# A change to a kernel

A Trainium2 kernel in raw Bass. Each change is traced through the code before it is run; then its result is given, and at the end why.

## The inputs

The reference program's inputs, by name, type and shape:

~~~text
x: float32 [4, 512, 512]
ctx_512: float32 [4, 512, 128]
L0_attn_Wq: float32 [512, 1024]
L0_attn_Wk: float32 [512, 1024]
L0_attn_Wv: float32 [512, 2048]
L0_attn_Wg: float32 [512, 2048]
L0_attn_Ws: float32 [512, 1024]
L0_attn_Wo: float32 [2048, 512]
L0_attn_g_norm_weight: float32 [128]
L0_ffn_gate_w: float32 [1408, 512]
L0_ffn_up_w: float32 [1408, 512]
L0_ffn_down_w: float32 [512, 1408]
L0_ffn_gate_s: float32 [1408]
L0_ffn_up_s: float32 [1408]
L0_ffn_down_s: float32 [512]
~~~

## The kernel

This version passes the check below. Parts that the changes do not touch are left out, as marked.

~~~python
import math
import concourse.bass as bass
from concourse import mybir
from contextlib import ExitStack
F32 = mybir.dt.float32
F32R = mybir.dt.float32r
ALU = mybir.AluOpType
ACT = mybir.ActivationFunctionType
AX = mybir.AxisListType
P = 128
B = 4
T = 512
D = 512
KT = D // P
TT = T // P
# ... lines 16 to 18 left out
PAIRS = 8
DK = 64
DV = 128
NSTEP = PAIRS * B
QK_SCALE = DK ** -0.5
CLAMP = 32.0
PROJ = 7
S, K, VG, Q = 0, 1, 2, 6
QH = 32
KVH = 8
DH = 16
X_SCALE = DH ** -0.5
ROWS = 64
# ... lines 32 to 37 stand in the diff
    if isinstance(value, int) and value <= 0:
        return
    eng.wait_ge(sem, value)
def mm3(pe, out, w, x, start, stop):
    (w_hi, w_lo), (x_hi, x_lo) = w, x
    pe.matmul(out, w_lo, x_hi, start=start, stop=False)
    pe.matmul(out, w_hi, x_lo, start=False, stop=False)
    return pe.matmul(out, w_hi, x_hi, start=False, stop=stop)
class Norm:
    def __init__(self, ctx, nc, name, acc, slots):
# ... lines 48 to 50 left out
        self.rstd = ctx.enter_context(nc.sbuf_tensor(name + "_rstd", [P, slots, TT], F32))
# ... lines 52 to 69 left out
    def statistics(self, b, slot, tiles=range(TT)):
# ... lines 71 to 78 left out
    def inverse_deviation(self, pool, slot, turn):
        nc = self.nc
        pool.wait_ge(self.mv_ready, turn + 1)
        nc.gpsimd.tensor_tensor(self.rstd[:, slot, :], self.mv[:, slot, :, 1], self.eps[:, :], ALU.add)\
            .then_inc(self.var_ready, 1)
        pool.wait_ge(self.var_ready, turn + 1)
        nc.gpsimd.tensor_tensor(self.rstd[:, slot, :], self.rstd[:, slot, :], self.minus_half[:, :], ALU.pow)\
            .then_inc(self.rstd_ready, 1)
# ... lines 87 to 97 left out
    def apply(self, engine, b, slot, turn, tiles=range(TT), on=None):
# ... lines 99 to 104 left out
def layer_program(nc, x, ctx_in, Wq, Wk, Wv, Wg, Ws, Wo, gw, gate_w, up_w, down_w, gate_s, up_s, down_s, out,
                  acc, ident, norm):
    with ExitStack() as ctx:
        place = {}
        def sb(name, shape, dt=F32):
            place[name] = (nc.sbuf_base + 31) // 32 * 32
            return ctx.enter_context(nc.sbuf_tensor("a_" + name, shape, dt))
        def over(name, old, shape):
            return nc.alloc_sbuf_tensor_at("x_" + name, shape, F32, offset=place[old])
        def sem(name):
            return ctx.enter_context(nc.semaphore("a_" + name))
# ... lines 116 to 122 left out
        qks_lo = sb("qks_lo", [P, KT, 3, P], F32R)
        vg_hi = sb("vg_hi", [P, KT, 4 * DV], F32R)
        vg_lo = sb("vg_lo", [P, KT, 4 * DV], F32R)
        wo_hi = sb("wo_hi", [P, 2, D], F32R)
# ... lines 127 to 143 stand in the diff
        wT = okn
        pv = flat[:, T:2 * T].rearrange("p (g m) -> p g m", m=DK)
        squares = flat.rearrange("p (g c) -> p g c", c=DV).bitcast(mybir.dt.bfloat16)
# ... lines 147 to 161 stand in the diff
        minus_half = sb("minus_half", [P, 2 * TT])
        zero = nc.alloc_sbuf_tensor_at("a_zero", [P, 1, 1], F32, offset=SBUF_LAST)
        ps = ctx.enter_context(nc.psum_tensor("a_ps", [P, 8, 512], F32))
        pj = [ps[:, 0, :], ps[:, 1, :]]
        ch = [ps[:, 2, :], ps[:, 3, :]]
# ... lines 167 to 172 stand in the diff
        first_x_in = [sem(f"first_x_in{half}") for half in range(2)]
        x_in = [sem(f"x_in{b}") for b in range(B)]
        gw_in = sem("gw_in")
# ... lines 176 to 181 stand in the diff
        raw_s_in = sem("raw_s_in")
# ... lines 183 to 197 left out
        proj_done = sem("proj_done")
        scores_done = sem("scores_done")
        key_states_done = sem("key_states_done")
        keysT_done = sem("keysT_done")
        diag_done = sem("diag_done")
        states_done = sem("states_done")
        oT_done = sem("oT_done")
        wo_done = sem("wo_done")
        okT_done = sem("okT_done")
        ok_done = sem("ok_done")
        pvT_done = sem("pvT_done")
        o_done = sem("o_done")
# ... lines 210 to 212 left out
        key_rows_ready = sem("key_rows_ready")
# ... lines 214 to 225 left out
        tanh_ready = sem("tanh_ready")
# ... lines 227 to 232 stand in the diff
        scan_done = sem("scan_done")
        rz_ready = sem("rz_ready")
        scores_masked = sem("scores_masked")
        key_state_ready = sem("key_state_ready")
        diag_masked = sem("diag_masked")
        state_ready = sem("state_ready")
        oTlo_ready = sem("oTlo_ready")
        added = sem("added")
        okn_ready = sem("okn_ready")
# ... lines 242 to 245 left out
        wT_ready = sem("wT_ready")
        og_ready = sem("og_ready")
# ... lines 248 to 259 left out
        def at(n, k):
            return isinstance(n, int) and n == k
# ... lines 262 to 305 left out
        mxb = [ps[:, 0, :], ps[:, 1, :], ps[:, 2, :]]
        exb = [ps[:, 3, :], ps[:, 4, :], ps[:, 5, :]]
        avb = ps[:, 6, :]
        trb = ps[:, 7, :]
# ... lines 310 to 317 stand in the diff
            return tb if u == 0 else trb
        def max_turns(first, q, s):
            if first and q == 0 and s < LEAD - EARLY:
# ... lines 321 to 334 left out
        def statistics_of(u):
            for turn, first_unit in NORM_UNIT.items():
                if u in (first_unit, first_unit + 1):
                    half = u - first_unit
# ... lines 339 to 350 left out
        def f_sem(name):
            return ctx.enter_context(nc.semaphore("f_" + name))
# ... lines 353 to 364 left out
        both = f_sb("both", [P, IC])
        ds = f_sb("ds", [P, 4 * KT])
        halves = f_sb("half", [P, IC])
# ... lines 368 to 417 left out
        f_added = f_sem("added")
# ... lines 419 to 606 left out
        def _(pool):
# ... lines 608 to 625 left out
            def operands(u, b, q):
                wait(pool, opsT_done, TILES * (u - 1))
                pool.wait_ge(keys_in[q % 2], 16 * (2 * b + q // 2 + 1))
                if u < 3:
                    pool.wait_ge(norm.done, TT)
                    rows = acc[:, 0:TT, P * q:P * (q + 1)]
                else:
                    pool.wait_ge(rows_in[q % 2], 16 * (2 * b + q // 2 + 1 - (2 - q % 2)))
                    rows = xrows[:, q % 2]
                rows = rows.rearrange("p t (h c) -> p t h c", c=DH)
                x = xq[q % 2]
                keys = krows[:, q % 2].rearrange("p t (h c) -> p t h c", c=DH)
# ... lines 638 to 646 left out
            def values_in(u, q):
                keys = krows[:, q % 2].rearrange("p t (h c) -> p t h c", c=DH)
                wait(pool, av_done, 8 * (u - 3))
                plus_zero(cv[:, q, :, :, 0:DH], keys).then_inc(values_ready, 1)
            def split_max(u, q):
# ... lines 652 to 655 left out
                pool.wait_ge(mhi_ready, u + 1)
# ... lines 657 to 663 stand in the diff
            norm.constants()
            pool.wait_ge(zeroed, 5)
# ... lines 666 to 672 stand in the diff
                pool.wait_ge(hi_ready, k)
# ... lines 674 to 687 left out
            def split_wo(p):
                pool.wait_ge(raw_wo_in, (p + 1) * 16)
                nc.gpsimd.tensor_tensor(raw_wo, raw_wo,
                                        gw_half[:, :].rearrange("p (k o) -> p k o", o=1).broadcast_to([P, 2, D]),
                                        ALU.mult).then_inc(wo_scaled, 1)
                pool.wait_ge(wo_scaled, p + 1)
                split(raw_wo, wo_hi[:, :, :], wo_lo[:, :, :], wo_hi_ready, wo_ready, p + 1)
# ... lines 695 to 700 stand in the diff
                pool.wait_ge(fac, FAC * n + 2)
                nc.gpsimd.tensor_tensor(f1[:, :], f2[:, :], eps[:, :], ALU.add).then_inc(fac, 1)
# ... lines 703 to 705 left out
                nc.gpsimd.tensor_tensor(f1[:, :], f2[:, :], rs[:, :], ALU.mult).then_inc(fac, 1)
            def scale_o(n):
                wait(pool, fac, FAC * n)
                wait(pool, og_ready, 2 * n)
                nc.gpsimd.tensor_tensor(og[:, :, :], og[:, :, :],
                                        f1[:, :].rearrange("p (g o) -> p g o", o=1).broadcast_to([P, 2 * TT, DV]),
                                        ALU.mult).then_inc(ogs_ready, 1)
            def step(n, p, j, first):
                last_pair = at(p, PAIRS - 1)
# ... lines 715 to 717 left out
                if n == NSTEP - 2:
                    clear_queries(0)
# ... lines 720 to 733 stand in the diff
                    pool.wait_ge(proj_done, PROJ * (n + 1) + Q)
# ... lines 735 to 835 left out
        def _(pe):
# ... lines 837 to 898 left out
            def transpose4(bank, blocks):
                for i, src in enumerate(blocks):
                    last = pe.transpose(bank[:, i * P:(i + 1) * P], src, ident[:, :])
                return last
            def keep_clock(count, bank=okb):
                for i in range(count):
                    pe.transpose(bank[:, 0:P], ident[:, :], ident[:, :])
# ... lines 906 to 914 left out
            def project(m, i, b, pair, prologue=False):
# ... lines 916 to 941 left out
                for k in range(KT):
# ... lines 943 to 949 left out
                    if i in (S, Q, K):
                        w = (S, Q, K).index(i)
                        mm = mm3(pe, bank, (qks_hi[:, k, w, :], qks_lo[:, k, w, :]),
                                 (xT_hi[:, k, b * T:(b + 1) * T], xT_lo[:, k, b * T:(b + 1) * T]), k == 0, k == KT - 1)
                    else:
                        t = b * T + (i - VG) * P
                        mm = mm3(pe, bank, (xT_hi[:, k, t:t + P], xT_lo[:, k, t:t + P]),
                                 (vg_hi[:, k, :], vg_lo[:, k, :]), k == 0, k == KT - 1)
                mm.then_inc(proj_done, 1)
            def key_scores(n):
# ... lines 960 to 994 stand in the diff
                for h in range(2):
                    transpose4(ob[h], [og[:, 2 * t + h, :] for t in range(TT)]).then_inc(oT_done, 1)
            def project_out(n, pair, tiles):
                pe.wait_ge(wo_ready, pair + 1)
                pe.wait_ge(oTlo_ready, oT_count(n))
                for t in tiles:
# ... lines 1001 to 1036 stand in the diff
                wait(pe, sub_ready, m)
                transpose4(tb, [eT[:, m % 2, i * P:(i + 1) * P] for i in range(TT)]).then_inc(e_done, 1)
# ... lines 1039 to 1045 stand in the diff
                    for i in groups:
                        project(n + 1, i, b1, pair1)
                into = n == NSTEP - 2
                key_scores(n)
                next_project(S, K)
                key_states(n)
                states(n, j)
# ... lines 1053 to 1062 stand in the diff
                next_project(VG + 1)
# ... lines 1064 to 1067 left out
                if into:
# ... lines 1069 to 1075 stand in the diff
                if into:
# ... lines 1077 to 1079 left out
                if into:
                    pe.wait_ge(opsT_ready, 3)
# ... lines 1082 to 1088 stand in the diff
                    project_out(n, pair0, (2, 3))
                pe.wait_ge(wT_ready, n + 1)
                if at(n, 0) or at(n, 1):
                    pe.wait_ge(xlo_ready, (n + 3) * KT)
                if into:
                    pe.wait_ge(opsT_ready, TILES)
                    max_pair(0, 2)
                diagonals(n)
# ... lines 1097 to 1102 stand in the diff
            def last_step(n):
                key_scores(n)
                max_pair(0, 5)
                key_states(n)
                pe.wait_ge(max_read, IN_VALUES)
# ... lines 1108 to 1122 stand in the diff
                values(n, B - 1)
                max_pair(0, 7)
                project_out(n, PAIRS - 1, (1, 2))
                max_pair(0, 8)
                project_out(n, PAIRS - 1, (3,))
# ... lines 1128 to 1145 left out
            for half in range(2):
                pe.wait_ge(first_x_in[half], 16)
                for k in range(KT):
                    for t in (2 * half, 2 * half + 1):
                        mm = pe.transpose(x_bank(0, k)[:, t * P:(t + 1) * P], acc[:, t, k * P:(k + 1) * P], ident[:, :])
# ... lines 1151 to 1280 left out
        def _(act):
# ... lines 1282 to 1299 left out
            def high_x(b, tiles=range(KT)):
                for k in tiles:
                    act.wait_ge(xt_done, b * KT + k + 1)
                    nc.scalar.copy(xT_hi[:, k, b * T:(b + 1) * T], x_bank(b, k)).then_inc(xhi_ready, 1)
            def keep_keys(src, m):
                wait(act, keys_turned, m - 1)
                nc.scalar.copy(keys[:, :], src).then_inc(keys_kept, 1)
            def keep_queries(src):
# ... lines 1308 to 1314 stand in the diff
                bank = pj[(b + turn_of(m, i)) % 2]
# ... lines 1316 to 1319 left out
                elif i == S:
                    act.wait_ge(clip_done, m + 1)
                    nc.scalar.activation(eT[:, m % 2, :], eT[:, m % 2, :], ACT.Exp).then_inc(eT_ready, 1)
                else:
                    nc.scalar.copy(v[:, b % 2, i - VG, :], bank[:, 0:2 * DV]).then_inc(v_ready, 1)
                    wait(act, og_ready, 2 * (m - 1))
                    nc.scalar.activation(gate[:, b % 2, i - VG, :], bank[:, 2 * DV:4 * DV], ACT.Tanh,
                                         scale=0.5).then_inc(tanh_ready, 1)
# ... lines 1328 to 1342 left out
            def rows_of_keys(m):
                act.wait_ge(keys_back, 16 * m)
                act.wait_ge(key_states_done, m)
                nc.scalar.copy(key_rows[:, :, :].rearrange("p i (b r) -> p b i r", b=4),
                               keys_turn[:, :, :, :]).then_inc(key_rows_ready, 1)
            def copy_e(m):
                act.wait_ge(e_done, m + 1)
                nc.scalar.copy(e[:, :, :].rearrange("p i c -> p (i c)"), tb).then_inc(e_ready, 1)
# ... lines 1351 to 1371 stand in the diff
                nc.scalar.activation(pv, pv, ACT.Exp, scale=QK_SCALE).then_inc(pv_ready, 1)
                if at(n, 0):
# ... lines 1374 to 1390 left out
                next_proj(VG + 3)
# ... lines 1392 to 1405 stand in the diff
            high_x(0)
# ... lines 1407 to 1417 left out
            def body(b, first, last):
                for q in range(4):
                    u = b * 4 + q
                    more = not (last and q > 1)
                    for s in range(16):
# ... lines 1423 to 1428 left out
                        for par in (1, 0):
                            act.wait_ge(score_done[par], 16 * u + s + 1)
                            nc.scalar.activation(prob[par][:, s % 4, :], score_bank(q, s, par), ACT.Exp,
                                                 scale=X_SCALE).then_inc(exp_done[par], 1)
# ... lines 1433 to 1479 left out
        def _(dve):
# ... lines 1481 to 1495 left out
            def add(u, b, q, g):
# ... lines 1497 to 1513 left out
            def clip(m, b):
                dve.wait_ge(proj_done, PROJ * m + 1)
                nc.vector.tensor_scalar(eT[:, m % 2, :], pj[b % 2], CLAMP, -CLAMP, ALU.min, ALU.max).then_inc(clip_done, 1)
            def gating(m, i, b):
                dve.wait_ge(tanh_ready, 4 * m + i - VG + 1)
# ... lines 1519 to 1558 stand in the diff
                    nc.vector.tensor_tensor(oT_lo[:, :, :].rearrange("p (t h) c -> p h t c", h=2)[:, h],
                                            ob[h].rearrange("p (t c) -> p t c", c=P),
                                            oT_hi[:, :, :].rearrange("p (t h) c -> p h t c", h=2)[:, h].bitcast(F32),
                                            ALU.subtract).then_inc(oTlo_ready, 1)
            def turn_e(m):
                dve.wait_ge(eT_ready, m + 1)
                dve.wait_ge(e_ready, m)
                nc.vector.transpose(e_turn[:, :, :, :],
                                    eT[:, m % 2, :].rearrange("p (i s r) -> p s i r", i=TT, s=4)).then_inc(e_turned, 1)
            def turn_keys(m):
# ... lines 1569 to 1575 stand in the diff
                wait(dve, oTlo_ready, oT_count(n - 1))
                nc.vector.transpose(og_turn[:, :, :, :],
                                    og[:, :, :].rearrange("p g (b r) -> p b g r", b=4)).then_inc(og_turned, 1)
            def low_turned(n):
                dve.wait_ge(oThi_ready, oT_count(n))
                nc.vector.tensor_tensor(oT_lo[:, :, :].rearrange("p g (b i) -> p b g i", b=4), og_turn[:, :, :, :],
                                        oT_hi[:, :, :].rearrange("p g (b i) -> p b g i", b=4).bitcast(F32),
                                        ALU.subtract).then_inc(oTlo_ready, 1)
            def add_out(n, b, tiles):
# ... lines 1585 to 1591 stand in the diff
                if TT - 1 in tiles:
                    dve.wait_ge(norm.stats_ready, b + 1)
                    norm.aggregate(b)
            def normalised_slots(n):
# ... lines 1596 to 1608 stand in the diff
                                        ALU.subtract).then_inc(sub_ready, 1)
            def slot_sum(n):
                dve.wait_ge(pv_ready, n + 1)
# ... lines 1612 to 1645 stand in the diff
                if at(n, 0):
                    low_x(2)
                if at(n, 1):
# ... lines 1649 to 1673 stand in the diff
                    reduce_max(0, 0, 3)
                    reduce_max(0, 0, 4)
# ... lines 1676 to 1688 stand in the diff
                statistics(n - 1, B - 3, (0,))
                scaled_weights(n)
# ... lines 1691 to 1694 left out
                mask_diagonal_blocks(n)
# ... lines 1696 to 1703 stand in the diff
                add_out(n, B - 2, (3,))
# ... lines 1705 to 1717 left out
            for i in range(4):
# ... lines 1719 to 1726 stand in the diff
# ... lines 1727 to 1774 left out
            def add_out(v, b):
                for t in range(TT):
                    dve.wait_ge(down_done, 4 * v + t + 1)
                    a = acc[:, TT * b + t, :]
                    nc.vector.tensor_tensor(a, a, down_bank(t), ALU.add).then_inc(f_added, 1)
# ... lines 1780 to 1861 left out
def decoder_layer(nc, x, ctx_in, Wq, Wk, Wv, Wg, Ws, Wo, gw, gate_w, up_w, down_w, gate_s, up_s, down_s, out):
    with ExitStack() as ctx:
        acc = ctx.enter_context(nc.sbuf_tensor("acc", [P, NTT, D], F32))
        ident = ctx.enter_context(nc.sbuf_tensor("ident", [P, P], F32))
        norm = Norm(ctx, nc, "norm", acc, B)
# ... lines 1867 to 1889 left out
~~~

## The check

Each version is built for the chip and then run in the instruction-level simulator with its race detector on. The run must end, and the outputs must be finite and agree with the reference within bounds. A version can fail by a data race, a semaphore race, a deadlock, NaN or inf, wrong values, a read of memory that it has not written, or a refusal by the build. The simulator fills memory that was never written with NaN and refuses most reads of bytes that still belong to an earlier tile.

## Change 1, to the kernel above

~~~diff
--- before.py
+++ after.py
@@ -32,6 +32,8 @@
 TILES = 5
 MAXROW = 3 * DH
 UNITS = B * 4
+CHUNK = P // 2
+CHUNKS = T // CHUNK
 INTER = 1408
 IC = INTER // P
 def wait(eng, sem, value):
@@ -127,17 +129,18 @@
         wo_lo = sb("wo_lo", [P, 2, D], F32R)
         queries = sb("queries", [P, T])
         keys = sb("keys", [P, T])
-        key_rows = sb("key_rows", [P, TT - 1, P])
-        keys_turn = sb("keys_turn", [P, 4, TT - 1, 32])
+        key_rows = sb("key_rows", [P, TT, P])
         e_turn = sb("e_turn", [P, 4, TT, 32])
-        key_state = sb("key_state", [P, TT - 1, DK])
+        key_state = sb("key_state", [P, CHUNKS - 1, DK])
         eT = sb("eT", [P, 2, T])
         e = sb("e", [P, TT, P])
         rz = sb("rz", [P, T])
-        state = sb("state", [P, TT - 1, DV])
+        state = sb("state", [P, CHUNKS - 1, DV])
         v = sb("v", [P, 2, TT, 2 * DV])
         gate = sb("gate", [P, 2, TT, 2 * DV])
-        causal = sb("causal", [P, 2, T])
+        causal = sb("causal", [P, 2 * TT * CHUNK])
+        keys_turn = causal[:, :].rearrange("p (s i x) -> p s i x", s=4, x=32)
+        causal = causal[:, :].rearrange("p (h i c) -> p h i c", h=2, c=CHUNK)
         og = sb("og", [P, 2 * TT, DV])
         flat = sb("flat", [P, 2 * T])
         okn = flat[:, 0:T]
@@ -147,15 +150,16 @@
         og_turn = sb("og_turn", [P, 4, 2 * TT, 32])
         oT_hi = sb("oT_hi", [P, 2 * TT, P], F32R)
         oT_lo = sb("oT_lo", [P, 2 * TT, P], F32R)
-        key_blocks = nc.dram_tensor("a_key_blocks", [4, 32, 4, (TT - 1) * 32], F32)
+        key_blocks = nc.dram_tensor("a_key_blocks", [4, 32, 4, TT * 32], F32)
         e_blocks = nc.dram_tensor("a_e_blocks", [4, 32, 4, TT * 32], F32)
         og_blocks = nc.dram_tensor("a_og_blocks", [4, 32, 4, 2 * TT * 32], F32)
-        mask = sb("mask", [P, 1, P])
+        mask = sb("mask", [P, 1, CHUNK])
         gw_half = sb("gw_half", [P, 1])
         mx = sb("mx", [P, 2 * TT])
         rowsum = sb("rowsum", [P, 2 * TT])
         rs = sb("rs", [P, 2 * TT])
         ss = sb("ss", [P, 2 * TT])
+        crossed_sums = sb("crossed_sums", [P, TT])
         f1 = sb("f1", [P, 2 * TT])
         f2 = sb("f2", [P, 2 * TT])
         eps = sb("eps", [P, 2 * TT])
@@ -167,6 +171,8 @@
         tb = ps[:, 4, :]
         okb = ps[:, 5, :]
         ob = [ps[:, 6, :], ps[:, 7, :]]
+        state_banks = (tb, ob[0])
+        slot_banks = (okb, ob[1])
         HALF = [slice(0, DK), slice(DK, P)]
         def x_bank(b, k):
             return ch[k % 2] if b == B - 1 else (ch + ob)[k]
@@ -176,6 +182,7 @@
         gw_ready = sem("gw_ready")
         zeroed = sem("zeroed")
         const_ready = sem("const_ready")
+        mask_ready = sem("mask_ready")
         xt_done = sem("xt_done")
         xhi_ready = sem("xhi_ready")
         xlo_ready = sem("xlo_ready")
@@ -227,6 +234,7 @@
         oThi_ready = sem("oThi_ready")
         pv_ready = sem("pv_ready")
         sq_done = sem("sq_done")
+        sums_placed = sem("sums_placed")
         e_ready = sem("e_ready")
         clip_done = sem("clip_done")
         gate_ready = sem("gate_ready")
@@ -310,8 +318,11 @@
         EARLY = 4
         LEAD = 6
         IN_VALUES = 10
+        LATE_OUT = NSTEP - 4
         def value_banks(n):
             return (okb, tb) if n == NSTEP - 1 else ob
+        def out_banks(n):
+            return (okb, tb) if n <= LATE_OUT else ob
         def operand_bank(u, i):
             return ch[i % 2] if u < 2 else trb
         def max_rows_bank(u):
@@ -657,7 +668,7 @@
                 nc.gpsimd.tensor_tensor(m[:, :, :, 1, :].bitcast(F32R), nm[:, q % 2], m[:, :, :, 0, :], ALU.subtract)\
                     .then_inc(mhl_ready, 1)
             nc.gpsimd.memset(ident[:, :], 0.0).then_inc(zeroed, 1)
-            nc.gpsimd.memset(mask[:, :, :], 1.0).then_inc(zeroed, 1)
+            nc.gpsimd.memset(flat[:, 0:P], 1.0).then_inc(zeroed, 1)
             nc.gpsimd.memset(minus_half[:, :], -0.5).then_inc(zeroed, 1)
             nc.gpsimd.memset(zero[:, :, :], 0.0).then_inc(zeroed, 1)
             nc.gpsimd.memset(eps[:, :], EPS).then_inc(zeroed, 1)
@@ -666,7 +677,7 @@
             pool.wait_ge(norm.const_ready, 3)
             nc.gpsimd.affine_select(out=ident[:, :], in_=ident[:, :], compare_op=ALU.not_equal, fill=1.0, base=0,
                                     pattern=[[-1, P]], channel_multiplier=1).then_inc(const_ready, 1)
-            nc.gpsimd.affine_select(out=mask[:, 0, :], in_=mask[:, 0, :], compare_op=ALU.is_ge, fill=0.0,
+            nc.gpsimd.affine_select(out=flat[:, 0:P], in_=flat[:, 0:P], compare_op=ALU.is_ge, fill=0.0,
                                     base=0, pattern=[[1, P]], channel_multiplier=-1).then_inc(const_ready, 1)
             def split(raw, hi, lo, hi_ready, ready, k):
                 nc.gpsimd.tensor_tensor(hi, raw, zero[:, :, :].broadcast_to(raw.shape), ALU.add).then_inc(hi_ready, 1)
@@ -695,6 +706,7 @@
             def factor(n):
                 wait(pool, sq_done, 2 * n + 2)
                 wait(pool, rs_ready, n + 1)
+                pool.wait_ge(sums_placed, n + 1)
                 nc.gpsimd.tensor_tensor(f1[:, :], rs[:, :], rs[:, :], ALU.mult).then_inc(fac, 1)
                 pool.wait_ge(fac, FAC * n + 1)
                 nc.gpsimd.tensor_tensor(f2[:, :], f1[:, :], ss[:, :], ALU.mult).then_inc(fac, 1)
@@ -720,14 +732,14 @@
                     clear_keys(0)
                     clear_keys(1)
                     operands(0, 0, 0)
-                if last_pair and j == 1:
-                    norm.inverse_deviation(pool, 0, 0)
                 if j == 3 and not last_pair:
                     pool.wait_ge(proj_done, PROJ * (n + 1))
                     split_q(p + 1)
-                if j == 0 and not at(p, 0):
-                    pool.wait_ge(wo_done, 4 * n)
+                if j == 1 and not at(p, 0):
+                    pool.wait_ge(wo_done, 4 * (n - 1))
                     split_wo(p)
+                if last_pair and j == 1:
+                    norm.inverse_deviation(pool, 0, 0)
                 if j == 2 and not last_pair:
                     pool.wait_ge(proj_done, PROJ * (n + 1) + K + 1)
                     split_k(p + 1)
@@ -960,35 +972,45 @@
                 pe.wait_ge(keys_kept, n + 1)
                 pe.wait_ge(queries_kept, n + 1)
                 wait(pe, diag_masked, n)
-                for i in range(TT):
-                    rows = slice(i * P, (i + 1) * P)
+                for c in range(CHUNKS):
+                    i, r = c // 2, c % 2
+                    rows = slice(c * CHUNK, (c + 1) * CHUNK)
                     for h in range(2):
-                        mm = pe.matmul(ch[h][:, rows], keys[HALF[h], rows], queries[HALF[h], rows], start=True, stop=True)
+                        mm = pe.matmul(ch[h][HALF[r], i * CHUNK:(i + 1) * CHUNK], keys[HALF[h], rows],
+                                       queries[HALF[h], rows], start=True, stop=True)
                 mm.then_inc(scores_done, 1)
             def rows_in_place(n):
                 pe.wait_ge(key_rows_ready, n + 1)
                 pe.wait_ge(e_ready, n + 1)
             def key_states(n):
                 rows_in_place(n)
-                pe.wait_ge(scores_masked, 2 * n + 1)
-                for i in range(TT - 1):
+                pe.wait_ge(scores_masked, 2 * n + 2)
+                for c in range(CHUNKS - 1):
+                    i, r = c // 2, c % 2
                     for h in range(2):
-                        mm = pe.matmul(ch[0][HALF[h], i * DK:(i + 1) * DK], key_rows[:, i, DK * h:DK * (h + 1)],
-                                       e[:, i, DK * h:DK * (h + 1)], start=True, stop=True)
+                        mm = pe.matmul(ch[r][HALF[h], i * DK:(i + 1) * DK], key_rows[HALF[r], i, DK * h:DK * (h + 1)],
+                                       e[HALF[r], i, DK * h:DK * (h + 1)], start=True, stop=True)
                 mm.then_inc(key_states_done, 1)
             def diagonals(n):
-                for i in range(TT):
-                    rows = slice(i * P, (i + 1) * P)
+                for c in range(CHUNKS):
+                    i, r = c // 2, c % 2
+                    rows = slice(c * CHUNK, (c + 1) * CHUNK)
                     for h in range(2):
-                        mm = pe.matmul(ch[h][:, rows], eT[HALF[h], n % 2, rows], wT[HALF[h], rows], start=True, stop=True)
+                        mm = pe.matmul(ch[h][HALF[r], i * CHUNK:(i + 1) * CHUNK], eT[HALF[h], n % 2, rows],
+                                       wT[HALF[h], rows], start=True, stop=True)
                 mm.then_inc(diag_done, 1)
             def states(n, j):
                 pe.wait_ge(v_ready, 4 * n + 4)
                 wait(pe, sub_ready, n)
-                for i in range(TT - 1):
+                wait(pe, wT_ready, n)
+                wait(pe, added, 4 * (n - 1))
+                wait(pe, og_ready, 2 * n)
+                wait(pe, sq_done, 2 * n)
+                for c in range(CHUNKS - 1):
+                    i, r = c // 2, c % 2
                     for h in range(2):
-                        mm = pe.matmul(tb[HALF[h], i * P:(i + 1) * P], e[:, i, DK * h:DK * (h + 1)],
-                                       v[:, j % 2, i, h * DV:(h + 1) * DV], start=True, stop=True)
+                        mm = pe.matmul(state_banks[r][HALF[h], i * DV:(i + 1) * DV], e[HALF[r], i, DK * h:DK * (h + 1)],
+                                       v[HALF[r], j % 2, i, h * DV:(h + 1) * DV], start=True, stop=True)
                 mm.then_inc(states_done, 1)
             def out_rows(n):
                 wait(pe, ogs_ready, n)
@@ -1001,36 +1023,40 @@
                     if t >= 2:
                         wait(pe, added, 4 * (n - 1) + t - 1)
                     for h in range(2):
-                        mm = mm3(pe, ob[t % 2], (oT_hi[:, 2 * t + h, :], oT_lo[:, 2 * t + h, :]),
+                        mm = mm3(pe, out_banks(n)[t % 2], (oT_hi[:, 2 * t + h, :], oT_lo[:, 2 * t + h, :]),
                                  (wo_hi[:, h, :], wo_lo[:, h, :]), h == 0, h == 1)
                     mm.then_inc(wo_done, 1)
             def slots(n):
                 pe.wait_ge(scores_masked, 2 * n + 2)
-                wait(pe, wT_ready, n)
-                for i in range(TT):
+                for c in range(CHUNKS):
+                    i, r = c // 2, c % 2
                     for h in range(2):
-                        pe.matmul(okb[DK * h:DK * (h + 1), i * P:(i + 1) * P], e[:, i, DK * h:DK * (h + 1)],
-                                  causal[:, h, i * P:(i + 1) * P], start=(i == 0), stop=False, skip_group_check=True)
-                for i in range(1, TT):
-                    pe.wait_ge(key_state_ready, 3 * n + i)
+                        pe.matmul(slot_banks[r][HALF[h], i * CHUNK:(i + 1) * CHUNK], e[HALF[r], i, DK * h:DK * (h + 1)],
+                                  causal[HALF[r], h, i, :], start=(i == 0), stop=False, skip_group_check=True)
+                for c in range(1, CHUNKS):
+                    i, r = c // 2, c % 2
+                    pe.wait_ge(key_state_ready, (CHUNKS - 1) * n + c)
                     for h in range(2):
-                        mm = pe.matmul(okb[HALF[h], i * P:(i + 1) * P], key_state[HALF[h], i - 1, :],
-                                       queries[HALF[h], i * P:(i + 1) * P], start=False, stop=True, skip_group_check=True)
+                        mm = pe.matmul(slot_banks[r][HALF[h], i * CHUNK:(i + 1) * CHUNK], key_state[HALF[h], c - 1, :],
+                                       queries[HALF[h], c * CHUNK:(c + 1) * CHUNK], start=False, stop=True,
+                                       skip_group_check=True)
                 mm.then_inc(okT_done, 1)
             def values(n, j):
                 ob = value_banks(n)
                 pe.wait_ge(diag_masked, n + 1)
-                if n < NSTEP - 1:
-                    wait(pe, added, 4 * n)
-                for t in range(TT):
+                if LATE_OUT < n < NSTEP - 1:
+                    pe.wait_ge(added, 4 * n)
+                for c in range(CHUNKS):
+                    i, r = c // 2, c % 2
                     for h in range(2):
-                        pe.matmul(ob[h][:, t * P:(t + 1) * P], causal[:, h, t * P:(t + 1) * P],
-                                  v[:, j % 2, t, h * DV:(h + 1) * DV], start=(t == 0), stop=False,
+                        pe.matmul(ob[h][HALF[r ^ h], i * P:(i + 1) * P], causal[HALF[r], h, i, :],
+                                  v[HALF[r], j % 2, i, h * DV:(h + 1) * DV], start=(i == 0), stop=False,
                                   skip_group_check=True)
-                for t in range(1, TT):
+                for c in range(1, CHUNKS):
+                    i, r = c // 2, c % 2
                     for h in range(2):
-                        mm = pe.matmul(ob[h][:, t * P:(t + 1) * P], wT[HALF[h], t * P:(t + 1) * P],
-                                       state[HALF[h], t - 1, :], start=False, stop=True, skip_group_check=True)
+                        mm = pe.matmul(ob[h][HALF[r ^ h], i * P:(i + 1) * P], wT[HALF[h], c * CHUNK:(c + 1) * CHUNK],
+                                       state[HALF[h], c - 1, :], start=False, stop=True, skip_group_check=True)
                 mm.then_inc(o_done, 1)
             def transpose_e(m):
                 pe.wait_ge(eT_ready, m + 1)
@@ -1039,7 +1065,7 @@
             def transpose_keys(m):
                 pe.wait_ge(keys_kept, m + 1)
                 wait(pe, wT_ready, m)
-                transpose4(okb, [keys[:, i * P:(i + 1) * P] for i in range(TT - 1)]).then_inc(keysT_done, 1)
+                transpose4(okb, [keys[:, i * P:(i + 1) * P] for i in range(TT)]).then_inc(keysT_done, 1)
             def step(n, p, j, first):
                 b1, pair1 = (j + 1) % B, p if j < B - 1 else p + 1
                 def next_project(*groups):
@@ -1053,10 +1079,10 @@
                 slots(n)
                 next_project(VG)
                 pe.wait_ge(okn_ready, n + 1)
-                pe.wait_ge(state_ready, 3 * n + 3)
-                transpose4(tb, [okn[:, t * P:(t + 1) * P] for t in range(TT)]).then_inc(ok_done, 1)
+                transpose4(okb, [okn[:, t * P:(t + 1) * P] for t in range(TT)]).then_inc(ok_done, 1)
                 pair0 = p if j else p - 1
                 if at(n, 0):
+                    pe.wait_ge(state_ready, CHUNKS - 1)
                     transpose_x(2, range(KT))
                 if at(n, 1):
                     transpose_x(3, (0, 1))
@@ -1069,7 +1095,8 @@
                     pe.wait_ge(opsT_ready, 1)
                     transpose_operands(0, 0, 2)
                 pe.wait_ge(pv_ready, n + 1)
-                transpose4(okb, [pv[:, 2 * t:2 * t + 2, :].rearrange("p h m -> p (h m)") for t in range(TT)])\
+                pe.wait_ge(state_ready, (CHUNKS - 1) * (n + 1))
+                transpose4(tb, [pv[:, 2 * t:2 * t + 2, :].rearrange("p h m -> p (h m)") for t in range(TT)])\
                     .then_inc(pvT_done, 1)
                 if at(n, 1):
                     transpose_x(3, (2, 3))
@@ -1082,7 +1109,7 @@
                     transpose_operands(0, 0, 4)
                     pe.wait_ge(wT_ready, n + 1)
                     max_pair(0, 0)
-                if not first:
+                if n > LATE_OUT:
                     project_out(n, pair0, (0, 1))
                     if into:
                         max_pair(0, 1)
@@ -1097,6 +1124,8 @@
                 if into:
                     max_pair(0, 3)
                 next_project(Q)
+                if not first and n <= LATE_OUT:
+                    project_out(n, pair0, (0, 1, 2, 3))
                 if into:
                     max_pair(0, 4)
                 values(n, j)
@@ -1108,15 +1137,15 @@
                 states(n, B - 1)
                 slots(n)
                 pe.wait_ge(okn_ready, n + 1)
-                pe.wait_ge(state_ready, 3 * n + 3)
-                transpose4(tb, [okn[:, t * P:(t + 1) * P] for t in range(TT)]).then_inc(ok_done, 1)
+                transpose4(okb, [okn[:, t * P:(t + 1) * P] for t in range(TT)]).then_inc(ok_done, 1)
+                pe.wait_ge(state_ready, (CHUNKS - 1) * (n + 1))
                 out_rows(n)
-                keep_clock(8)
+                keep_clock(8, tb)
                 pe.wait_ge(pv_ready, n + 1)
-                transpose4(okb, [pv[:, 2 * t:2 * t + 2, :].rearrange("p h m -> p (h m)") for t in range(TT)])\
+                transpose4(tb, [pv[:, 2 * t:2 * t + 2, :].rearrange("p h m -> p (h m)") for t in range(TT)])\
                     .then_inc(pvT_done, 1)
                 max_pair(0, 6)
-                keep_clock(10, tb)
+                keep_clock(10)
                 pe.wait_ge(wT_ready, n + 1)
                 diagonals(n)
                 project_out(n, PAIRS - 1, (0,))
@@ -1308,7 +1337,7 @@
                 nc.scalar.copy(queries[:, :], src).then_inc(queries_kept, 1)
             def copy_key_rows(m):
                 act.wait_ge(keysT_done, m + 1)
-                nc.scalar.copy(key_rows[:, :, :].rearrange("p i c -> p (i c)"), okb[:, 0:(TT - 1) * P])\
+                nc.scalar.copy(key_rows[:, :, :].rearrange("p i c -> p (i c)"), okb)\
                     .then_inc(key_rows_ready, 1)
             def copy_proj(m, i, b):
                 act.wait_ge(proj_done, PROJ * m + turn_of(m, i) + 1)
@@ -1351,21 +1380,28 @@
             def square_sums(n, half):
                 ob = value_banks(n)
                 if half:
+                    act.wait_ge(o_done, n + 1)
+                else:
                     act.wait_ge(og_ready, 2 * n + 1)
-                else:
-                    act.wait_ge(o_done, n + 1)
                 for t in range(TT):
                     g = 2 * t + half
                     sq = nc.scalar.activation(squares[:, g, 0:DV], ob[half][:, t * P:(t + 1) * P], ACT.Square,
-                                              scale=DV ** -0.5, accum_out=ss[:, g:g + 1])
+                                              scale=DV ** -0.5,
+                                              accum_out=crossed_sums[:, t:t + 1] if half else ss[:, g:g + 1])
                 sq.then_inc(sq_done, 1)
+            def place_sums(n):
+                act.wait_ge(sq_done, 2 * n + 1)
+                for r in range(2):
+                    sums = nc.scalar.copy(ss[HALF[r], :].rearrange("p (t h) -> p t h", h=2)[:, :, 1],
+                                          crossed_sums[HALF[1 - r], :])
+                sums.then_inc(sums_placed, 1)
             def step(n, p, j, first):
                 b1 = (j + 1) % B
                 def next_proj(*groups):
                     for i in groups:
                         copy_proj(n + 1, i, b1)
                 if not first:
-                    square_sums(n - 1, 1)
+                    square_sums(n - 1, 0)
                 into = n == NSTEP - 2
                 next_proj(S, K, VG)
                 act.wait_ge(sub_ready, n + 1)
@@ -1392,14 +1428,16 @@
                 if into:
                     copy_queries(0, 0, 4)
                 next_proj(Q)
-                square_sums(n, 0)
+                square_sums(n, 1)
+                place_sums(n)
             def last_step(n):
-                square_sums(n - 1, 1)
+                square_sums(n - 1, 0)
                 act.wait_ge(sub_ready, n + 1)
                 nc.scalar.activation(pv, pv, ACT.Exp, scale=QK_SCALE).then_inc(pv_ready, 1)
                 copy_oT(n)
+                square_sums(n, 1)
+                place_sums(n)
                 square_sums(n, 0)
-                square_sums(n, 1)
                 copy_keys(1, 1)
                 for i in range(1, TILES):
                     copy_queries(1, 1, i)
@@ -1519,40 +1557,44 @@
                 nc.vector.scalar_tensor_tensor(out=gate[:, b % 2, i - VG, :], in0=gate[:, b % 2, i - VG, :],
                                                scalar=1.0, in1=pj[(b + turn_of(m, i)) % 2][:, 2 * DV:4 * DV], op0=ALU.add,
                                                op1=ALU.mult).then_inc(gate_ready, 1)
-            def inverse_z(m):
+            def running_z(m):
                 dve.wait_ge(eT_ready, m + 1)
                 nc.vector.tensor_tensor_scan(rz[:, :], eT[:, m % 2, :], eT[:, m % 2, :], 0.0, ALU.add, ALU.bypass)\
                     .then_inc(scan_done, 1)
+            def inverse_z(m):
                 dve.wait_ge(scan_done, m + 1)
                 nc.vector.reciprocal(rz[:, 0:T // 2], rz[:, 0:T // 2]).then_inc(rz_ready, 1)
                 nc.vector.reciprocal(rz[:, T // 2:T], rz[:, T // 2:T]).then_inc(rz_ready, 1)
             def mask_scores(n):
                 dve.wait_ge(scores_done, n + 1)
                 for h in range(2):
-                    nc.vector.tensor_tensor(causal[:, h, :].rearrange("p (i t) -> p i t", t=P),
-                                            ch[h].rearrange("p (i t) -> p i t", t=P),
-                                            mask[:, 0:1, :].broadcast_to([P, TT, P]), ALU.mult).then_inc(scores_masked, 1)
+                    nc.vector.tensor_tensor(causal[:, h, :, :], ch[h][:, 0:TT * CHUNK].rearrange("p (i t) -> p i t", t=CHUNK),
+                                            mask[:, 0:1, :].broadcast_to([P, TT, CHUNK]), ALU.mult).then_inc(scores_masked, 1)
             def running_key_states(n):
                 dve.wait_ge(key_states_done, n + 1)
                 nc.vector.tensor_copy(key_state[:, 0, :], ch[0][:, 0:DK]).then_inc(key_state_ready, 1)
-                for i in range(1, TT - 1):
-                    dve.wait_ge(key_state_ready, 3 * n + i)
-                    nc.vector.tensor_tensor(key_state[:, i, :], key_state[:, i - 1, :], ch[0][:, i * DK:(i + 1) * DK], ALU.add)\
-                        .then_inc(key_state_ready, 1)
+                for c in range(1, CHUNKS - 1):
+                    i, r = c // 2, c % 2
+                    dve.wait_ge(key_state_ready, (CHUNKS - 1) * n + c)
+                    nc.vector.tensor_tensor(key_state[:, c, :], key_state[:, c - 1, :], ch[r][:, i * DK:(i + 1) * DK],
+                                            ALU.add).then_inc(key_state_ready, 1)
             def mask_diagonal_blocks(n):
                 dve.wait_ge(diag_done, n + 1)
+                if n < NSTEP - 1:
+                    dve.wait_ge(key_rows_ready, n + 2)
                 for h in range(2):
-                    masked_h = nc.vector.tensor_tensor(causal[:, h, 0:T].rearrange("p (i t) -> p i t", t=P),
-                                                       ch[h].rearrange("p (i t) -> p i t", t=P),
-                                                       mask[:, 0:1, :].broadcast_to([P, TT, P]), ALU.mult)
+                    masked_h = nc.vector.tensor_tensor(causal[:, h, :, :],
+                                                       ch[h][:, 0:TT * CHUNK].rearrange("p (i t) -> p i t", t=CHUNK),
+                                                       mask[:, 0:1, :].broadcast_to([P, TT, CHUNK]), ALU.mult)
                 masked_h.then_inc(diag_masked, 1)
             def running_states(n):
                 dve.wait_ge(states_done, n + 1)
-                nc.vector.tensor_copy(state[:, 0, :], tb[:, 0:DV]).then_inc(state_ready, 1)
-                for i in range(1, TT - 1):
-                    dve.wait_ge(state_ready, 3 * n + i)
-                    nc.vector.tensor_tensor(state[:, i, :], state[:, i - 1, :], tb[:, i * DV:(i + 1) * DV], ALU.add)\
-                        .then_inc(state_ready, 1)
+                nc.vector.tensor_copy(state[:, 0, :], state_banks[0][:, 0:DV]).then_inc(state_ready, 1)
+                for c in range(1, CHUNKS - 1):
+                    i, r = c // 2, c % 2
+                    dve.wait_ge(state_ready, (CHUNKS - 1) * n + c)
+                    nc.vector.tensor_tensor(state[:, c, :], state[:, c - 1, :], state_banks[r][:, i * DV:(i + 1) * DV],
+                                            ALU.add).then_inc(state_ready, 1)
             def low_oT(n):
                 for h in range(2):
                     dve.wait_ge(oThi_ready, oT_count(n, h))
@@ -1569,7 +1611,7 @@
                 dve.wait_ge(keys_kept, m + 1)
                 dve.wait_ge(key_rows_ready, m)
                 nc.vector.transpose(keys_turn[:, :, :, :],
-                                    keys[:, 0:(TT - 1) * P].rearrange("p (i s r) -> p s i r", i=TT - 1, s=4))\
+                                    keys[:, :].rearrange("p (i s r) -> p s i r", i=TT, s=4))\
                     .then_inc(keys_turned, 1)
             def turn_output(n):
                 dve.wait_ge(ogs_ready, n)
@@ -1585,7 +1627,7 @@
                 for t in tiles:
                     wait(dve, wo_done, 4 * (n - 1) + t + 1)
                     a = acc[:, TT * b + t, :]
-                    nc.vector.tensor_tensor(a, a, ob[t % 2], ALU.add).then_inc(added, 1)
+                    nc.vector.tensor_tensor(a, a, out_banks(n)[t % 2], ALU.add).then_inc(added, 1)
             def statistics(n, b, tiles=range(TT)):
                 dve.wait_ge(added, 4 * n)
                 norm.statistics(b, b, tiles)
@@ -1596,13 +1638,16 @@
                 dve.wait_ge(okT_done, n + 1)
                 dve.wait_ge(rz_ready, 2 * n + 2)
                 wait(dve, sq_done, 2 * n)
-                nc.vector.tensor_tensor(okn, okb, rz[:, :], ALU.mult).then_inc(okn_ready, 1)
+                pairs = ps[:, 5:8:2, 0:TT * CHUNK].rearrange("p r (i c) -> p i r c", c=CHUNK)
+                nc.vector.tensor_tensor(okn.rearrange("p (i r c) -> p i r c", r=2, c=CHUNK), pairs,
+                                        rz[:, :].rearrange("p (i r c) -> p i r c", r=2, c=CHUNK), ALU.mult)\
+                    .then_inc(okn_ready, 1)
             def slot_maxima(n):
                 dve.wait_ge(ok_done, n + 1)
-                scores = tb.rearrange("p (g m) -> p g m", m=DK)
+                scores = okb.rearrange("p (g m) -> p g m", m=DK)
                 nc.vector.tensor_reduce(mx[:, :], scores, AX.X, ALU.max).then_inc(mx_ready, 1)
             def less_maxima(n):
-                scores = tb.rearrange("p (g m) -> p g m", m=DK)
+                scores = okb.rearrange("p (g m) -> p g m", m=DK)
                 dve.wait_ge(mx_ready, n + 1)
                 nc.vector.tensor_tensor(pv, scores,
                                         mx[:, :].rearrange("p (g o) -> p g o", o=1).broadcast_to([P, 2 * TT, DK]),
@@ -1612,34 +1657,37 @@
                 nc.vector.tensor_reduce(rowsum[:, :], pv, AX.X, ALU.add).then_inc(sum_ready, 1)
             def scaled_weights(n):
                 dve.wait_ge(pvT_done, n + 1)
-                nc.vector.tensor_tensor(wT, okb, rz[:, :], ALU.mult).then_inc(wT_ready, 1)
+                nc.vector.tensor_tensor(wT, tb, rz[:, :], ALU.mult).then_inc(wT_ready, 1)
             def slot_reciprocals(n):
                 dve.wait_ge(sum_ready, n + 1)
                 nc.vector.reciprocal(rs[:, :], rowsum[:, :]).then_inc(rs_ready, 1)
             def gated_output(n, j, half):
                 ob = value_banks(n)
                 if half:
+                    dve.wait_ge(sq_done, 2 * n + 1)
+                else:
                     dve.wait_ge(o_done, n + 1)
-                else:
-                    dve.wait_ge(sq_done, 2 * n + 1)
-                nc.vector.tensor_tensor(og[:, :, :].rearrange("p (t h) c -> p t h c", h=2)[:, :, half, :],
-                                        ob[half].rearrange("p (t c) -> p t c", c=DV),
-                                        gate[:, j % 2, :, half * DV:(half + 1) * DV], ALU.mult).then_inc(og_ready, 1)
+                for rows, banked in [(HALF[r], HALF[1 - r]) for r in range(2)] if half else [(slice(0, P),) * 2]:
+                    gated = nc.vector.tensor_tensor(og[rows, :, :].rearrange("p (t h) c -> p t h c", h=2)[:, :, half, :],
+                                                    ob[half][banked, :].rearrange("p (t c) -> p t c", c=DV),
+                                                    gate[rows, j % 2, :, half * DV:(half + 1) * DV], ALU.mult)
+                gated.then_inc(og_ready, 1)
             def step(n, p, j, first):
                 b1 = (j + 1) % B
                 norm_now = at(p, PAIRS - 1) and j > 0
                 into = n == NSTEP - 2
+                late = n <= LATE_OUT
                 mask_scores(n)
                 if not first:
-                    gated_output(n - 1, (j - 1) % B, 0)
+                    gated_output(n - 1, (j - 1) % B, 1)
                 clip(n + 1, b1)
                 turn_e(n + 1)
                 running_key_states(n)
                 if not first:
                     turn_output(n)
+                normalised_slots(n)
+                turn_keys(n + 1)
                 running_states(n)
-                turn_keys(n + 1)
-                normalised_slots(n)
                 gating(n + 1, VG, b1)
                 slot_maxima(n)
                 less_maxima(n)
@@ -1649,25 +1697,29 @@
                     low_x(3, (0, 1))
                 gating(n + 1, VG + 1, b1)
                 slot_sum(n)
+                scaled_weights(n)
                 gating(n + 1, VG + 2, b1)
-                scaled_weights(n)
                 slot_reciprocals(n)
                 if at(n, 1):
                     low_x(3, (2, 3))
+                running_z(n + 1)
                 if not first:
                     low_turned(n)
+                if late:
+                    mask_diagonal_blocks(n)
                 gating(n + 1, VG + 3, b1)
                 if into:
                     reduce_max(0, 0, 0)
-                if not first:
+                if not first and not late:
                     add_out(n, (j - 1) % B, (0, 1))
                 if into:
                     reduce_max(0, 0, 1)
-                if not first:
+                if not first and not late:
                     add_out(n, (j - 1) % B, (2, 3))
                 if into:
                     reduce_max(0, 0, 2)
-                mask_diagonal_blocks(n)
+                if not late:
+                    mask_diagonal_blocks(n)
                 if norm_now and not into:
                     statistics(n, j - 1)
                 if into:
@@ -1676,13 +1728,15 @@
                 if norm_now and not into:
                     norm.apply(dve, j - 1, j - 1, j - 1)
                 inverse_z(n + 1)
-                gated_output(n, j, 1)
+                if not first and late:
+                    add_out(n, (j - 1) % B, (0, 1, 2, 3))
+                gated_output(n, j, 0)
             def last_step(n):
                 mask_scores(n)
-                gated_output(n - 1, B - 2, 0)
+                gated_output(n - 1, B - 2, 1)
                 running_key_states(n)
+                normalised_slots(n)
                 running_states(n)
-                normalised_slots(n)
                 slot_maxima(n)
                 less_maxima(n)
                 reduce_max(0, 0, 5)
@@ -1696,8 +1750,8 @@
                 reduce_max(0, 0, 6)
                 statistics(n - 1, B - 3, (3,))
                 add_out(n, B - 2, (0,))
+                gated_output(n, B - 1, 0)
                 gated_output(n, B - 1, 1)
-                gated_output(n, B - 1, 0)
                 reduce_max(0, 0, 7)
                 add_out(n, B - 2, (1, 2))
                 reduce_max(0, 0, 8)
@@ -1719,8 +1773,12 @@
                 gating(0, VG + i, 0)
                 if i == 1:
                     low_x(1)
+            running_z(0)
             inverse_z(0)
             dve.wait_ge(const_ready, 2)
+            for r in range(2):
+                nc.vector.tensor_copy(mask[HALF[r], 0, :], flat[HALF[r], CHUNK * r:CHUNK * (r + 1)]).then_inc(mask_ready, 1)
+            dve.wait_ge(mask_ready, 2)
             each_pair(dve, step)
             last_step(NSTEP - 1)
             output_and_max()
~~~

### Trace

1. Hunks in order.
 - Constants: CHUNK=64, CHUNKS=8.
 - Buffers: `key_rows` has 4 blocks, `key_state` and `state` have 7 slots, `causal` holds 512 floats, `keys_turn` becomes a view of `causal`, `key_blocks` widens, `mask` is [P,1,64], `crossed_sums` is new.
 - PSUM: `state_banks` = banks 4 and 6, `slot_banks` = banks 5 and 7. `out_banks(n)` = banks 5 and 4 for n ≤ 28, else `ob`.
 - Semaphores: `mask_ready`, `sums_placed`.
 - Pool: the mask is built in `flat`; `split_wo` moves to j==1, ahead of `inverse_deviation`; `factor` gains a wait.
 - PE: all six attention products are chunked; the `ok` and `pv` transposes swap banks; `project_out` moves for n ≤ 28.
 - ACT: the halves swap order; `place_sums` is new.
 - DVE: chunked masks and sums, crossed `gated_output`, moved `turn_keys`, `running_z`, `mask_diagonal_blocks`, `add_out`.

2. Shapes. `causal` as `(s i x)` with s=4, x=32 gives i=4; as `(h i c)` with h=2, c=64 it also gives i=4. `key_scores` at c=0 writes `ch[h][0:64, 0:64]`; at c=3, i=1, r=1, partitions 64–127, columns 64–127; at c=7, columns 192–255. Each `ch[h]` has columns 0–255 filled on all partitions, exactly what `mask_scores` reads. `key_states` ends at c=6 (i=3, r=0), which explains the fourth `key_rows` block. `states` at c=6 ends at column 511. Bytes per partition: +512 −1536 +1024 +2048 −2048 −256 and about 32, a net decrease.

3. Mask. Does the second half hold the right triangle? `flat[HALF[r], CHUNK * r:CHUNK * (r + 1)]` takes the two diagonal 64×64 blocks, each with t ≥ s. DVE waits `const_ready` 2 before the copy and `mask_ready` 2 before `each_pair`. Its first `okn` write into `flat` comes later on the same queue. Any `over` on `flat` is in lines left out.

4. Is the alias of `keys_turn` on `causal` safe? `turn_keys(n + 1)` now follows `normalised_slots(n)`, which waits `okT_done` n+1, so `slots(n)` has finished reading `causal`. The DMA round trip ends in `rows_of_keys`, which waits `keys_back` and increments `key_rows_ready`. The next writer, `mask_diagonal_blocks(n)`, has `dve.wait_ge(key_rows_ready, n + 2)`. At n=30 that is 32, met by the keys of m=31; at n=31 no turn occurs and the wait is skipped. The later `mask_scores(n+1)` follows on DVE, and its `scores_done` follows `values(n)` in PE order.

5. Can that wait deadlock? `rows_of_keys(n+1)` needs `key_states_done` n+1 and the DMA started by `turn_keys(n+1)`; both precede the mask in their queues. Its place in ACT's step is left out. The ACT copies visible need projections which PE issues before `diagonals`, or Q right after it; neither visibly needs `diag_masked` n+1.

6. Accumulation bits. In `slots`, c=0 and c=1 have `start` in different banks, and h picks different quadrants. In `values`, c=0 and c=1 go to `HALF[0 ^ h]` and `HALF[1 ^ h]`, so each clears only its own quadrants. The PSUM page of the Trainium skill says the clear covers the bank on the written quadrants only, so nothing already summed is lost. The state terms use `start=False` on set bits and add.

7. Row tiles. `values` c=7, h=0 uses row tile 64 into `ob[0]` upper half, and the next pass c=1, h=0 uses row tile 0 there, two matmuls later. On silicon the Trainium skill warns of collisions between row tiles on one bank and quadrant. Both are on the one in-order PE queue, which the Tensor page gives as starting and completing in program order, so the sums land in order. The hazard is one of overlap on the chip; no printed line excludes it, and it is kept as a residual risk.

8. Crossed half. For h=1, chunk parity r sits at `HALF[1-r]`. `gated_output` reads `ob[1][HALF[1-r]]`, with `gate` and `og` on `HALF[r]`: tokens match. Only one input is in SBUF, so the two-SBUF-input quadrant hazard does not apply. `place_sums` waits `sq_done` 2n+1, then copies `crossed_sums[HALF[1-r]]` into `ss[HALF[r]]` at odd g. `factor` waits `sums_placed` n+1.

9. Order of halves. ACT `square_sums(n,1)` and DVE `gated_output(n,j,0)` both wait `o_done` n+1 but touch `ob[1]` and `ob[0]`. Then gated half 1 waits `sq_done` 2n+1, and squares half 0 waits `og_ready` 2n+1. Banks are exchanged without overlap. The last step has the same order in `(okb, tb)`.

10. Reuse of `ob` by `states` and `slots`. `states(n)` waits `og_ready` 2n and `sq_done` 2n, so both readers of `values(n-1)` are finished. At n=0 those waits are skipped; are prologue `x_bank` reads done? `key_states(0)` waits `scores_masked` 2, issued on DVE after `low_x(1)`, which subtracts the high copies. For `transpose_x(2)` at n=0, `okn_ready` and `state_ready` 7 free banks 6 and 7.

11. Banks 4 and 5 through a middle step, n=5: `states` waits `wT_ready` 5 and `added` 16; `normalised_slots` reads okb and ob[1] (`5:8:2`); the `ok` transpose waits `okn_ready` 6; the `pv` transpose into tb waits `state_ready` 42; `wT_ready` 6 then frees tb, and `pv_ready` implies `less_maxima` is done with okb. `project_out(5)` follows and writes okb, tb; t=2 waits `added` 17. DVE `add_out(5)` gives `added` 20, which `states(6)` requires.

12. Switch at n=29: `states` waits `added` 112, produced in step 28. `project_out(29)` uses `ob` after `state_ready` and `okn_ready`, and `values` waits `added` 116. Norm statistics begin at n=29, with `add_out` early again. Pool at n=29 runs `split_wo(7)` (waiting `wo_done` 112) before `inverse_deviation`, so the weights needed for `added` 116 precede the wait on `mv_ready`; a cycle is avoided. For n=4p+1, `wo_done` 4(n−1)=16p marks the last use of the former pair.

13. `running_z(n+1)` writes `rz` after `scaled_weights(n)` on the same queue, and `inverse_z` waits `scan_done`. `squares` overlay `okn` and `pv`: half 1 waits `o_done`, and the next `okn` write waits `sq_done` 2n.

14. Last step. `keep_clock(8, tb)` follows the `state_ready` wait; `keep_clock(10)` on okb follows `pv_ready`. `out_rows` into `ob` follows `okn_ready` and `state_ready`. `max_pair(0, 6)` now runs while tb holds `pv`; its bank rule is left out. `max_pair(0,7)` and `(0,8)` run with tb and okb holding values and ob holding outputs, which points to banks 0 and 1.

15. Weighing: no printed line yields a fault. The riskiest access is `keys_turn` over `causal`, closed by `dve.wait_ge(key_rows_ready, n + 2)` and by `turn_keys` after `normalised_slots`. Residual risk is the hidden bank choice of `max_pair`, hidden overlays, and the row-tile overlap. The forecast is a pass.

Verdict before the run: it passes the check (chance of passing: 72 in 100).

### Result

The version failed with a data race.

~~~text
PsumBankConflict: PSUM bank conflict (core 0): PE WRITE(a_ps) and the earlier PE WRITE(a_ps) both use PSUM bank 7, partitions 0-31, and nothing orders them: the earlier instruction is PE instruction #229 and engine PE is only synchronized with PE instructions through #200. PSUM collision: two Tensor Engine matmuls from different row tiles (stationary operands at SBUF partitions 64 and 0, tiling mode 64x64) write the same PSUM bank quadrant (partitions 0-63 and 0-63) without ordering. The PE array runs different row tiles of one tiling mode concurrently; on trn2 this is NRT error 1004 (PSUM_COLLISION) at 4 or more fp32 columns per matmul and silently wrong sums at 1-2 columns.
Prior Instruction I-3028 :  PE Matmult out=[dt.float32@a_ps_set+3776:[[4096, 64], [1, 64]]] in=[dt.float32@a_causal_set+32960:[[512, 64], [1, 64]], dt.float32@a_e_set+33152:[[512, 64], [1, 64]]] start_tensor_calc=False stop_tensor_calc=False tile_size=(64, 64) tile_position=(64, 0) 
Current Instruction I-3031 :  PE Matmult wait:S[a_key_state_ready]>=1 out=[dt.float32@a_ps_set+3584:[[4096, 64], [1, 64]]] in=[dt.float32@a_queries_set+64:[[512, 64], [1, 64]], dt.float32@a_key_state_set:[[448, 64], [1, 64]]] start_tensor_calc=False stop_tensor_calc=True tile_size=(64, 64) tile_position=(0, 0) 
~~~

## Trying a fix

Step 7 saw this hazard in `values`; the message names its twin in `slots`. Prior I-3028 reads `e` and `causal` on row tile 64 and writes offset 3776 = 7·512 + 192: c=7, h=0, bank 7, partitions 0–63. Current I-3031 reads `queries` +64 on row tile 0 and writes 3584 = 7·512: c=1, h=0, the same partitions. Chunking the first loop over `HALF[r]` made its row tile r, while the second loop's is h, so they clash wherever r differs from h. `key_state_ready` does not cover the first loop, and queue order is not enough. A repair can make each second loop wait for its first loop's completion. `values` has the same slip. Both operand halves are fixed by their data, so a semaphore fits better than a new layout.

~~~diff
--- before.py
+++ after.py
@@ -236,4 +236,5 @@
         sq_done = sem("sq_done")
         sums_placed = sem("sums_placed")
+        within_done = sem("within_done")
         e_ready = sem("e_ready")
         clip_done = sem("clip_done")
@@ -1032,6 +1033,9 @@
                     i, r = c // 2, c % 2
                     for h in range(2):
-                        pe.matmul(slot_banks[r][HALF[h], i * CHUNK:(i + 1) * CHUNK], e[HALF[r], i, DK * h:DK * (h + 1)],
-                                  causal[HALF[r], h, i, :], start=(i == 0), stop=False, skip_group_check=True)
+                        mm = pe.matmul(slot_banks[r][HALF[h], i * CHUNK:(i + 1) * CHUNK],
+                                       e[HALF[r], i, DK * h:DK * (h + 1)], causal[HALF[r], h, i, :],
+                                       start=(i == 0), stop=False, skip_group_check=True)
+                mm.then_inc(within_done, 1)
+                pe.wait_ge(within_done, 2 * n + 1)
                 for c in range(1, CHUNKS):
                     i, r = c // 2, c % 2
@@ -1050,7 +1054,9 @@
                     i, r = c // 2, c % 2
                     for h in range(2):
-                        pe.matmul(ob[h][HALF[r ^ h], i * P:(i + 1) * P], causal[HALF[r], h, i, :],
-                                  v[HALF[r], j % 2, i, h * DV:(h + 1) * DV], start=(i == 0), stop=False,
-                                  skip_group_check=True)
+                        mm = pe.matmul(ob[h][HALF[r ^ h], i * P:(i + 1) * P], causal[HALF[r], h, i, :],
+                                       v[HALF[r], j % 2, i, h * DV:(h + 1) * DV], start=(i == 0), stop=False,
+                                       skip_group_check=True)
+                mm.then_inc(within_done, 1)
+                pe.wait_ge(within_done, 2 * n + 2)
                 for c in range(1, CHUNKS):
                     i, r = c // 2, c % 2
~~~

The last matmul of each first loop increments `within_done`, and PE waits for it before the row tile changes. Matmuls complete in order, so that covers all sixteen. `slots` and `values` alternate once per n, giving counts 2n+1 and 2n+2, and each increment is already queued ahead of its wait. The other chunked products keep one row tile per bank. The new risks are one more semaphore and faults hidden behind the first, such as the bank of `max_pair(0, 6)` or the alias of `keys_turn`. Chance of passing: 71 in 100.

The patched version failed with a data race.

~~~text
RaceCondition: Single-core race (core 0)
WRITE(a_rz) without proper synchronization with prior op READ(a_rz) which is DVE instruction #52, but this WRITE is only synchronized with DVE instructions through #51.
Prior Instruction I-20943 : DVE TensorTensor wait:S[a_pvT_done]>=1 out=[dt.float32@a_flat_set:[[1024, 128], [1, 512]]] in=[dt.float32@a_ps_set+2048:[[4096, 128], [1, 512]], dt.float32@a_rz_set:[[512, 128], [1, 512]]] op=AluOpType.mult  update:S[a_wT_ready]++1
[cut]
~~~

### A second try, on top of the first

The row-tile fault is gone; another one that it hid now shows. Prior I-20943 is `scaled_weights(0)`: it waits `pvT_done` 1, reads `rz`, and its completion increments `wT_ready`. It is DVE instruction #52. The later write of `rz` is synchronized only through #51; its line is cut, but `running_z(n + 1)`, the scan, is the next printed writer. It waits `eT_ready` only, which says nothing of that read, and step 13 relied on the queue alone. Before the change the scan sat in `inverse_z`, behind `mask_diagonal_blocks`, whose `diag_done` follows `wT_ready` through PE. Moving it early lost that order. The scan has to wait `wT_ready` m, skipped at m=0. The other reused buffers checked, `causal`, `crossed_sums`, `ss` and `og`, have semaphore chains.

~~~diff
--- before.py
+++ after.py
@@ -1566,4 +1566,5 @@
             def running_z(m):
                 dve.wait_ge(eT_ready, m + 1)
+                wait(dve, wT_ready, m)
                 nc.vector.tensor_tensor_scan(rz[:, :], eT[:, m % 2, :], eT[:, m % 2, :], 0.0, ALU.add, ALU.bypass)\
                     .then_inc(scan_done, 1)
~~~

`wT_ready` m is the increment of `scaled_weights(m-1)`, queued earlier on DVE, so the wait orders the `rz` read before the scan and cannot deadlock there. The earlier read in `normalised_slots` is covered too, and `inverse_z` still waits `scan_done`. What remains is later code this run never reached: `mask_diagonal_blocks` writing over `keys_turn`, the crossed half, the switch at n=29 and the last step with `max_pair(0, 6)`. None shows a printed fault, but some lines are hidden. Chance of passing: 72 in 100.

The patched version passed the check.

The run confirms both waits on `within_done` together with the `wT_ready` wait; the patched version was not run on a chip. It cures the faults, keeping the chunking and the early scan. The wait in `values` answers no message and was not tested alone. Given up is the overlap of first and second loops, also where r = h and no row tile changes. No printed line shows another place to mend.

## Why change 1 failed

The rule is in the message and on the PSUM page of the Trainium skill: different row tiles of one tiling mode may not write one quadrant of a bank at the same time, and software must order them. Before the change the first loop contracted over all 128 partitions, `e[:, i, ...]`, and each quadrant met one 64-row tile. A chip could be harmed: 64 columns are above the 4 at which the page measured error 1004.

The second fault's rule is the race detector's: on DVE a write needs a semaphore chain or an explicit drain after an earlier read of the same bytes, even though both are on one engine. Between the read and the scan the DVE queue also holds `gating(n + 1, VG + 2, b1)` and `slot_reciprocals(n)`. The run shows that the check refuses the missing chain; it does not show wrong values on a chip.

The trace in hindsight. Step 7 found the right hazard in `values`, a later place than the one reported, and kept it only as a residual risk. It rested on matmuls "starting and completing in program order". In-order start and finish do not prevent overlap: the tensor page gives starts about 4 ns apart for different tiles and calls them concurrent. Step 7 granted that no printed line excludes the overlap, but treated it as a matter for the chip alone; the check's race detector refuses it.

The same test was not put to `slots`, which comes earlier. Step 6 read it only for accumulation bits. Setting `e[HALF[r], ...]` beside `key_state[HALF[h], c - 1, :]`, both into `slot_banks[r][HALF[h], ...]`, shows the clash at r=1, h=0. Tracing `key_state_ready` back to `key_states_done` shows that it orders nothing after `key_states`.

Step 13 met the second fault's lines and accepted `running_z(n+1)` after `scaled_weights(n)` "on the same queue". It checked where the scan's result goes, not which wait had ordered the scan before it was moved.

Step 15's "no printed line yields a fault" is therefore false. The hazard in `values` was real by the same rule, though no failing run reached it; the patched version separates those writes with a wait.

To carry over. When a matmul's contraction is cut into pieces on different row tiles, list row tile, bank and quadrant for every product into an accumulator. Where two row tiles of one tiling mode meet in one bank and quadrant, look for a wait on the earlier matmul's completion or an explicit drain, since PE queue order does not serve. When an instruction is moved earlier, list the waits it used to stand behind and ask which accesses they ordered.
